# A change to a kernel

A Trainium2 kernel in raw Bass. Each change is traced through the code before it is run; then its result is given, and at the end why.

## The inputs

From the reference program:

~~~python
kernel_name = 'mk_gnn_preln_d1_gnn_r32_a978c8'
~~~

The reference program's inputs, by name, type and shape:

~~~text
x: float32 [3125, 64]
src: int32 [100000]
dst: int32 [100000]
edge_attr_64: float32 [100000, 64]
L0_gnn_enc_node_w: float32 [64, 64]
L0_gnn_enc_node_b: float32 [64]
L0_gnn_enc_edge_w: float32 [64, 64]
L0_gnn_enc_edge_b: float32 [64]
L0_gnn_ln_g: float32 [4, 64]
L0_gnn_ln_b: float32 [4, 64]
L0_gnn_mlp1_w: float32 [4, 64, 128]
L0_gnn_mlp1_b: float32 [4, 128]
L0_gnn_mlp_ln_g: float32 [4, 128]
L0_gnn_mlp_ln_b: float32 [4, 128]
L0_gnn_mlp2_w: float32 [4, 128, 64]
L0_gnn_mlp2_b: float32 [4, 64]
L0_gnn_t: float32 [4]
~~~

## The kernel

This version passes the check below. Parts that the changes do not touch are left out, as marked.

~~~python
import concourse.bass as bass
from concourse import mybir
from contextlib import ExitStack
F32 = mybir.dt.float32
BF16 = mybir.dt.bfloat16
I32 = mybir.dt.int32
U32 = mybir.dt.uint32
ALU = mybir.AluOpType
ACT = mybir.ActivationFunctionType
AX = mybir.AxisListType
N, H, E, L = 3125, 64, 100000, 4
H2 = 2 * H
MSG_EPS, DEN_EPS, LN_EPS = 1e-07, 1e-16, 1e-05
ROUND = 12582912.0
FAR = -1.0e30
P = 128
SUB = 4
CH = P * SUB
NCH = 98
HALF = NCH * CH
HALF_AT = E - HALF
assert HALF_AT <= HALF and NCH % 2 == 0 and HALF_AT % SUB == 0
CUT_COL = (HALF_AT - 1) - (NCH - 1) * CH
assert 0 <= CUT_COL < CH
NP, NK = 125, 25
assert NP * NK == N
WIDTHS = (3, 4, 4, 4, 4, 4, 2)
GW = max(WIDTHS)
GROUPS = [(sum(WIDTHS[:j]), w) for j, w in enumerate(WIDTHS)]
assert sum(WIDTHS) == NK
NG = len(GROUPS)
ECOLS = E // NP
HB = 20
NHB = ECOLS // HB
assert NHB % 2 == 0 and NHB * HB == ECOLS and 2 * NHB <= NCH - 4
SB = 500
NSB = E // SB
assert NSB * SB == E
EMPTY_ROW = 2 * HALF
PRE = 2
RING = 4
USES = [len(range(b, NCH, RING)) for b in range(RING)]
NPAIR = NCH // 2
PRING = 7
PUSES = NPAIR // PRING
assert PUSES * PRING == NPAIR
PAHEAD = PRING - 1
M_STORES = ((NPAIR + 1) // 2, NPAIR // 2)
HOT_AT = 2
HOT_END = HOT_AT + 2 * NHB
assert HOT_END + 5 < NCH
def program(nc, x, src, dst, attr, enc_w, enc_b, edge_w, edge_b, ln_g, ln_b, w1, b1, g1, bb1, w2, b2, t, out):
    ctx = ExitStack()
    with ctx:
        ctx.enter_context(nc.allow_non_contiguous_dma(reason="columns of parameters"))
        def sb(name, shape, dt=F32):
            return ctx.enter_context(nc.sbuf_tensor(name, shape, dt))
        def pb(name, shape, dt=F32):
            return ctx.enter_context(nc.psum_tensor(name, shape, dt))
        def sem(name):
            return ctx.enter_context(nc.semaphore(name))
        z_rows = nc.dram_tensor("z_rows", (N, H), F32, kind="Internal").ap()
        sw_rows = nc.dram_tensor("sw_rows", (2 * HALF + 1, 2 * H), F32, kind="Internal").ap()
        max_cols = nc.dram_tensor("max_cols", (H, HALF), F32, kind="Internal").ap()
        attr_cols = nc.dram_tensor("attr_cols", (NPAIR, P, 2 * CH), F32, kind="Internal").ap()
        rank_of = nc.dram_tensor("rank_of", (E,), I32, kind="Internal").ap()
        src_sorted = nc.dram_tensor("src_sorted", (E, 1), I32, kind="Internal").ap()
        dst_sorted = nc.dram_tensor("dst_sorted", (E, 1), I32, kind="Internal").ap()
        attr_sorted = nc.dram_tensor("attr_sorted", (E, H), F32, kind="Internal").ap()
# ... lines 70 to 89 left out
        lng_now = sb("lng_now", [NP, H])
        lnb_now = sb("lnb_now", [NP, H])
# ... lines 92 to 97 left out
        def two(name, shape, dt=F32):
            return [sb(f"{name}{s}", shape, dt) for s in range(2)]
# ... lines 100 to 105 left out
        M = two("M", [P, 2 * CH + 1])
        S = two("S", [P, CH])
        W = two("W", [P, CH])
# ... lines 109 to 123 left out
        hres = sb("hres", [NP, NK, H])
# ... lines 125 to 133 left out
        rs2 = two("rs2_", [NP, GW])
# ... lines 135 to 187 left out
        pA = pb("pA", [P, CH])
        pH = pb("pH", [P, CH])
        pX = [pb(f"pX{s}", [P, CH]) for s in range(2)]
        pR = [pb(f"pR{s}", [P, CH]) for s in range(2)]
        pT = [pb(f"pT{s}", [P, CH]) for s in range(2)]
        def messages_bank(c, first_layer):
            return pX[c % 2] if first_layer else (pX + [pA])[c % 3]
        def falls_bank(c, first_layer):
            return pR[c % 2] if first_layer else (pR + [pH])[c % 3]
        par_in = sem("par_in")
        dst_in = sem("dst_in")
        x_loaded = sem("x_loaded")
        consts = sem("consts")
        dve_consts = sem("dve_consts")
        fall_ready, zero_stored = sem("fall_ready"), sem("zero_stored")
        src_in, src_f_ready, idx_tp, idx_ready = (sem(n) for n in ("src_in", "src_f_ready", "idx_tp", "idx_ready"))
        hot_in, hot_ready, hot_used, hist_done, cum_step, cum_mm = (sem(n) for n in ("hot_in", "hot_ready", "hot_used", "hist_done", "cum_step", "cum_mm"))
        seam_known, seam_k_known, rows_known = sem("seam_known"), sem("seam_k_known"), sem("rows_known")
        order_step, order_tp, order_known = sem("order_step"), sem("order_tp"), sem("order_known")
        block_in, block_seen, rank_summed, rank_mm, rank_ready, rank_stored, rank_base, rank_base_mm = (
            sem(n) for n in ("block_in", "block_seen", "rank_summed", "rank_mm", "rank_ready", "rank_stored", "rank_base", "rank_base_mm"))
        cols_in, move_in, move_ready, moved, move_free, resorted_in = (
            sem(n) for n in ("cols_in", "move_in", "move_ready", "moved", "move_free", "resorted_in"))
        enc_in, enc_tp, enc_sb, enc_mm, enc_out = (sem(n) for n in ("enc_in", "enc_tp", "enc_sb", "enc_mm", "enc_out"))
        z_linear, z_ready, z_stored = sem("z_linear"), sem("z_ready"), sem("z_stored")
        layer_par = sem("layer_par")
        attr_loaded = [sem(f"attr_loaded{s}") for s in range(2)]
        cols_loaded = [sem(f"cols_loaded{b}") for b in range(PRING)]
        cols_stored = [sem(f"cols_stored{b}") for b in range(PRING)]
        gathered = [sem(f"gathered{b}") for b in range(RING)]
        m_stored = [sem(f"m_stored{s}") for s in range(2)]
        sw_stored = [sem(f"sw_stored{s}") for s in range(2)]
        attr_tp = sem("attr_tp")
        attr_sb = sem("attr_sb")
        x_mm = sem("x_mm")
        r_done = sem("r_done")
        u_done = sem("u_done")
        u_ps_done = sem("u_ps_done")
        m_done = sem("m_done")
        d_done = sem("d_done")
        dm_done = sem("dm_done")
        um_done = sem("um_done")
        decay_done = sem("decay_done")
        ex_done = sem("ex_done")
        s_done = sem("s_done")
        rex_done = sem("rex_done")
        sw_done = sem("sw_done")
        back_tp = sem("back_tp")
        back_sb = sem("back_sb")
        seam_in, seam_max, seam_exp, seam_mean, seam_tp = (sem(n) for n in ("seam_in", "seam_max", "seam_exp", "seam_mean", "seam_tp"))
        node_in = [sem(f"node_in{j}") for j in range(NG)]
        agg_done = sem("agg_done")
        node_tp = sem("node_tp")
        node_t_sb = sem("node_t_sb")
        y_mm = sem("y_mm")
        sd1_done = sem("sd1_done")
        y_hat_done = sem("y_hat_done")
        hat_tp = sem("hat_tp")
        hid_done = sem("hid_done")
        o_mm = sem("o_mm")
        hres_done = sem("hres_done")
        sd2_done = sem("sd2_done")
        sum1_done, sum2_done = sem("sum1_done"), sem("sum2_done")
        out_ready, out_stored = sem("out_ready"), sem("out_stored")
        sp_passed, pool_passed, pe_passed, act_passed = (sem(f"{n}_passed") for n in ("sp", "pool", "pe", "act"))
        N_PAR = 2 + 9 + 4 + 2
        def done(turn):
            return turn + (1 + PRE)
        def value(engine, v):
            return v if isinstance(v, int) else engine.snap(v)
        def hot_at(n):
            return 400 + (n % 2) * 2 * HB
        def hot_batch(c):
            n, odd = divmod(c - HOT_AT, 2)
            return None if odd or not 0 <= n < NHB else n
        def attr_t(c):
            return attr_pair[(c // 2) % PRING][:, (c % 2) * CH:(c % 2 + 1) * CH]
        def edge_rows(ap, h, first):
            return ap[bass.ds(first, CH), :].rearrange("(p t) c -> p t c", t=SUB)
        block = ctx.enter_context(nc.Block())
        @block.sync
        def _(sp):
            sp.dma_start(x_in[:, :, :], x.rearrange("(p k) c -> p k c", k=NK)).then_inc(x_loaded, 16)
            def load_windows(table, signal):
                for h in range(2):
                    first = h * HALF_AT
                    sp.dma_start(dst_win[:, h, 1:], table[first:first + HALF].rearrange("(q j) -> q j", j=CH)).then_inc(signal, 16)
                    tail = table[first:first + HALF - CH].rearrange("(q j) -> q j", j=CH)
                    sp.dma_start(dst_win[1:NCH, h, 0:1], tail[:, CH - 1:CH]).then_inc(signal, 16)
                sp.dma_start(seam_dst[:, :], table[HALF_AT - 1:HALF_AT + 1][None, :].to_broadcast([H, 2])).then_inc(signal, 16)
            def load_src(table, signal):
                for h in range(2):
                    sp.dma_start(src_win[:, h, :], table[h * HALF_AT:h * HALF_AT + HALF].rearrange("(q j) -> q j", j=CH)).then_inc(signal, 16)
# ... lines 281 to 285 left out
            with sp.If(unsorted != 0):
                sp.sem_inc(rank_stored, 16)
                for sweep in range(2):
                    with sp.Fori(0, NSB) as b:
                        turn = sp.snap(b + sweep * NSB)
                        sp.wait_ge(block_seen, turn + 1)
                        sp.sem_inc(sp_passed, 1)
                        sp.dma_start(dst_all[:, :], dst[bass.ds(b * SB, SB)][None, :].to_broadcast([NP, SB])).then_inc(block_in, 16)
                        if sweep:
                            sp.wait_ge(rank_ready, b + 1)
                            sp.sem_inc(sp_passed, 1)
                            sp.dma_start(rank_of[bass.ds(b * SB, SB)][None, :], rank_row[:, :]).then_inc(rank_stored, 16)
                sp.wait_ge(rank_stored, 16 * (NSB + 1))
                sp.dma_start(rank_cols[:, :], rank_of.rearrange("(p c) -> p c", c=ECOLS)).then_inc(cols_in, 16)
                sp.dma_start(src_cols[:, :], src.rearrange("(p c) -> p c", c=ECOLS)).then_inc(cols_in, 16)
                with sp.Fori(0, ECOLS) as c:
                    sp.wait_ge(move_free, c + 1)
                    sp.sem_inc(sp_passed, 1)
                    sp.dma_start(move_attr[:, :], attr.rearrange("(p c) h -> p c h", c=ECOLS)[:, bass.ds(c, 1), :].rearrange("p o h -> p (o h)")).then_inc(move_in, 16)
                sp.wait_ge(move_free, ECOLS + 1)
# ... lines 306 to 311 left out
            def load_attr(table, c):
                for h in range(2):
                    sp.dma_start(attr_in[c % 2][:, :, h, :], edge_rows(table, h, h * HALF_AT + c * CH)).then_inc(attr_loaded[c % 2], 16)
            def load_cols(q):
                sp.dma_start(attr_pair[q % PRING][:, :], attr_cols[q, :, :]).then_inc(cols_loaded[q % PRING], 16)
            def store_m(g0, q):
                sp.wait_ge(m_done, done(g0 + 2 * q + 1))
                sp.dma_start(max_cols[:, 2 * q * CH:2 * (q + 1) * CH], M[q % 2][H:P, 1:2 * CH + 1]).then_inc(m_stored[q % 2], 16)
            def store_sw(g0, c):
                sp.wait_ge(back_sb, 2 * g0 + 2 * (c + 1 + PRE))
                sp.dma_start(sw_rows[2 * c * CH:2 * (c + 1) * CH, :].rearrange("(p e) c -> p (e c)", e=2 * SUB),
                             sw_out[c % 2][:, :, :, :, :].rearrange("p h t s c -> p (h t s c)")).then_inc(sw_stored[c % 2], 16)
# ... lines 324 to 342 left out
            def store_z(j):
                k0, w = GROUPS[j]
                sp.dma_start(z_rows.rearrange("(p k) c -> p k c", k=NK)[:, k0:k0 + w, :], z[:, k0:k0 + w, :]).then_inc(z_stored, 16)
            for j in range(NG):
                sp.wait_ge(enc_out, j + 1)
# ... lines 348 to 353 left out
            def next_layer(g0):
                for c in range(NCH):
                    if c % 2 == 0:
                        sp.wait_ge(x_mm, done(g0 + (c - 1)))
                        load_cols((c // 2 + PAHEAD) % NPAIR)
                    if c >= 2:
                        store_sw(g0, c - 2)
            def end_layer(l, g0, seam_at, seam_row, seam_chunk):
# ... lines 362 to 384 left out
                for j in range(NG):
                    sp.wait_ge(z_ready, zg + (j + 1))
                    sp.sem_inc(sp_passed, 1)
                    store_z(j)
# ... lines 389 to 394 left out
            for j, (k0, w) in enumerate(GROUPS):
                sp.wait_ge(out_ready, j + 1)
                sp.dma_start(out.rearrange("(p k) c -> p k c", k=NK)[:, k0:k0 + w, :], x_in[:, k0:k0 + w, :]).then_inc(out_stored, 16)
            sp.wait_ge(z_stored, 16 * NG * (L + 1))
            for b in range(PRING):
                sp.wait_ge(cols_loaded[b], 16 * ((L - 1) * PUSES + (1 if b < PAHEAD else 0)))
            sp.wait_ge(out_stored, 16 * NG)
        @block.gpsimd
        def _(pool):
# ... lines 404 to 417 left out
            with pool.If(unsorted != 0):
                pool.sem_inc(move_free, 1)
                with pool.Fori(0, ECOLS) as c:
                    pool.wait_ge(move_in, c * 16 + 16)
                    pool.wait_ge(move_ready, c + 1)
                    pool.sem_inc(pool_passed, 1)
                    for table, rows in ((attr_sorted, move_attr), (src_sorted, move_src), (dst_sorted, move_dst)):
                        pool.indirect_dma_start(table, bass.IndirectOffsetOnAxis(move_rank[:, :].bitcast(U32), 0),
# ... lines 426 to 429 left out
            def layer(l, first_layer=False):
                pool.wait_ge(z_stored, l * (16 * NG) + 16 * NG)
                pool.sem_inc(pool_passed, 1)
                g0 = value(pool, l * NCH)
                for c in range(NCH):
                    if c >= RING or not first_layer:
                        pool.wait_ge(x_mm, done(g0 + (c - RING)))
                        pool.sem_inc(pool_passed, 1)
                    for h in range(2):
                        for t4 in range(SUB):
                            pool.indirect_dma_start(
                                zsrc[c % RING][:, t4, h, :], None, z_rows,
                                bass.IndirectOffsetOnAxis(idx_all[:, h, t4, c:c + 1].bitcast(U32), 0)).then_inc(gathered[c % RING], 16)
                if first_layer:
                    pool.wait_ge(zero_stored, 16)
                    pool.wait_ge(rows_known, 1)
                for s in range(2):
                    pool.wait_ge(sw_stored[s], l * (8 * NCH) + 8 * (NCH + 2))
                pool.sem_inc(pool_passed, 1)
                for j, (k0, w) in enumerate(GROUPS):
                    for k in range(k0, k0 + w):
                        pool.indirect_dma_start(
                            node_sw[:, k, :, :].rearrange("p s c -> p (s c)"), None, sw_rows,
                            bass.IndirectOffsetOnAxis(row_idx[:, k:k + 1].bitcast(U32), 0)).then_inc(node_in[j], 16)
            layer(0, first_layer=True)
            with pool.Fori(1, L) as l:
                layer(l)
        @block.scalar
        def _(act):
            for h in range(2):
                rows = slice(h * H, h * H + H)
                act.dma_start(edge_b2[rows, :], edge_b[:, None]).then_inc(par_in, 16)
            act.dma_start(t_all[:, :], t[None, :].to_broadcast([P, L])).then_inc(par_in, 16)
            act.dma_start(enc_wb[0:H, :], enc_w).then_inc(par_in, 16)
            act.dma_start(enc_wb[H:H + 1, :], enc_b[None, :]).then_inc(par_in, 16)
            act.dma_start(w1b[0:H, :, :], w1.rearrange("l c n -> c l n")).then_inc(par_in, 16)
            act.dma_start(w1b[H:H + 1, :, :], b1[None, :, :]).then_inc(par_in, 16)
            act.dma_start(w2_all[:, :, :], w2.rearrange("l c n -> c l n")).then_inc(par_in, 16)
            act.dma_start(g1_all[:, :], g1.rearrange("l c -> c l")).then_inc(par_in, 16)
            act.dma_start(bb1_all[:, :], bb1.rearrange("l c -> c l")).then_inc(par_in, 16)
            for all_, dram in ((lng_all, ln_g), (lnb_all, ln_b)):
                act.dma_start(all_[:, 0:L - 1, :], dram[None, 1:L, :].to_broadcast([NP, L - 1, H])).then_inc(par_in, 16)
                act.dma_start(all_[:, L - 1:L, :], dram[None, 0:1, :].to_broadcast([NP, 1, H])).then_inc(par_in, 16)
            act.dma_start(b2_all[:, :, :], b2[None, :, :].to_broadcast([NP, L, H])).then_inc(par_in, 16)
            act.wait_ge(dve_consts, 1)
            for h in range(2):
                rows = slice(h * H, h * H + H)
                act.dma_start(edge_w2[rows, rows], edge_w).then_inc(par_in, 16)
            act.wait_ge(enc_in, 1)
            act.activation(scr2[:, :], scr[:, :], ACT.Sqrt, bias=eps_col[0:NP, :]).then_inc(enc_in, 1)
            for j, (k0, w) in enumerate(GROUPS):
                act.wait_ge(enc_tp, j + 1)
                if j >= 2:
# ... lines 483 to 494 left out
            def layer(l, first_layer=False):
                act.wait_ge(layer_par, l + 1)
                g0, q0 = value(act, l * NCH), value(act, l * (NCH // 2))
                def attr_to_sb(c):
                    act.wait_ge(attr_tp, done(c))
                    q = c // 2
                    if q >= PRING and c % 2 == 0:
                        act.wait_ge(cols_stored[q % PRING], 16 * (q // PRING))
                        act.wait_ge(x_mm, done(2 * (q - PRING) + 1))
                    act.activation(attr_t(c), pA[:, :], ACT.Copy).then_inc(attr_sb, 1)
                def messages(c):
                    s = c % 2
                    act.wait_ge(x_mm, done(g0 + c))
                    act.wait_ge(rex_done, done(g0 + (c - 2)))
                    act.activation(r[s][:, :], messages_bank(c, first_layer)[:, :], ACT.Relu, bias=edge_b2[:, :]).then_inc(r_done, 1)
                    act.wait_ge(r_done, done(g0 + c))
                    act.activation(u[s][:, :], r[s][:, :], ACT.Copy, scale=t_now[:, 0:1]).then_inc(u_done, 1)
                    act.activation(messages_bank(c, first_layer)[:, :], r[s][:, :], ACT.Copy, scale=t_now[:, 0:1]).then_inc(u_ps_done, 1)
                def exps(c):
                    act.wait_ge(dm_done, done(g0 + c))
                    act.activation(decay[c % 2][:, :], falls_bank(c, first_layer)[:, :], ACT.Exp).then_inc(decay_done, 1)
                    act.wait_ge(um_done, done(g0 + c))
                    act.activation(messages_bank(c, first_layer)[:, :], messages_bank(c, first_layer)[:, :], ACT.Exp).then_inc(ex_done, 1)
                def copy_out(c):
                    act.wait_ge(sw_stored[c % 2], q0 * 16 + (c // 2 + 1) * 16)
                    act.wait_ge(back_tp, done(g0 + c))
                    for b in range(2):
                        act.activation(sw_out[c % 2][:, :, 2 * b:2 * b + 2, :, :].rearrange("p h t s c -> p (t s) h c"),
                                       pT[b][:, :].rearrange("p (a h c) -> p a h c", a=4, h=2), ACT.Copy).then_inc(back_sb, 1)
                def hot_numbers(n):
                    if n >= 1:
                        act.wait_ge(hot_used, n)
                    act.activation(pH[0:NP, hot_at(n):hot_at(n) + 2 * HB].rearrange("p (s c) -> p s c", s=2),
                                   hi_lo[:, :, n * HB:(n + 1) * HB], ACT.Copy).then_inc(hot_in, 1)
# ... lines 529 to 531 left out
                for c in range(NCH):
# ... lines 533 to 537 left out
                    exps(c)
                    if first_layer and hot_batch(c) is not None:
                        hot_numbers(hot_batch(c))
                copy_out(NCH - 1)
                act.wait_ge(seam_max, l + 1)
                act.activation(seam_e[:, :], seam_m[:, :], ACT.Exp).then_inc(seam_exp, 1)
                act.activation(set_sqrt[:, :], eps_col[0:1, :], ACT.Sqrt)
                G0 = value(act, l * NG)
                def to_sb(j):
                    act.wait_ge(node_tp, done(G0 + j))
                    act.wait_ge(y_mm, done(G0 + (j - 2)))
                    w = GROUPS[j][1]
                    act.activation(node_t[j % 2][0:H, 0:w * NP], (pA, pH)[j % 2][0:H, 0:w * NP], ACT.Copy).then_inc(node_t_sb, 1)
                def deviation1(j):
                    act.wait_ge(y_mm, done(G0 + j))
                    w = GROUPS[j][1]
                    for k in range(w):
                        last = act.activation(sq1[j % 2][:, k, :], pX[j % 2][0:NP, k * H2:(k + 1) * H2], ACT.Square,
                                              accum_out=sum1[j % 2][:, k:k + 1])
                    last.then_inc(sum1_done, 1)
                    act.wait_ge(sum1_done, G0 + (j + 1))
                    act.activation(sd1[j % 2][:, 0:w], sum1[j % 2][:, 0:w], ACT.Sqrt, bias=eps_col[0:NP, :],
                                   scale=1.0 / H2).then_inc(sd1_done, 1)
                def deviation2(j):
                    act.wait_ge(hres_done, done(G0 + j))
                    k0, w = GROUPS[j]
                    for k in range(w):
                        last = act.activation(sq2[j % 2][:, k, :], hres[:, k0 + k, :], ACT.Square,
                                              accum_out=sum2[j % 2][:, k:k + 1])
                    last.then_inc(sum2_done, 1)
                    act.wait_ge(sum2_done, G0 + (j + 1))
                    act.activation(sd2[j % 2][:, 0:w], sum2[j % 2][:, 0:w], ACT.Sqrt, bias=eps_col[0:NP, :],
                                   scale=1.0 / H).then_inc(sd2_done, 1)
                def hidden(j):
                    act.wait_ge(hat_tp, done(G0 + j))
                    act.wait_ge(o_mm, done(G0 + (j - 2)))
                    w = GROUPS[j][1]
                    act.activation(hid_t[j % 2][:, 0:w * NP], pT[j % 2][:, 0:w * NP], ACT.Relu,
                                   bias=bb1_now[:, :], scale=g1_now[:, :]).then_inc(hid_done, 1)
                def relu_z(j):
                    act.wait_ge(z_linear, G0 + (j + 1))
                    act.sem_inc(act_passed, 1)
                    k0, w = GROUPS[j]
                    act.activation(z[:, k0:k0 + w, :], z[:, k0:k0 + w, :], ACT.Relu).then_inc(z_ready, 1)
                to_sb(0)
                deviation1(0)
                to_sb(1)
                for j in range(NG + 1):
                    if j < NG:
                        hidden(j)
                    if j + 1 < NG:
                        deviation1(j + 1)
                    if j + 2 < NG:
                        to_sb(j + 2)
                    if j >= 1:
                        deviation2(j - 1)
                    if j >= 2:
                        relu_z(j - 2)
                relu_z(NG - 1)
            layer(0, first_layer=True)
            with act.Fori(1, L) as l:
                layer(l)
        @block.tensor
        def _(pe):
            pe.wait_ge(consts, 8)
            pe.wait_ge(dve_consts, 5)
            pe.wait_ge(par_in, 16 * N_PAR)
            for j, (k0, w) in enumerate(GROUPS):
                pe.wait_ge(enc_in, 3)
                if j >= 2:
                    pe.wait_ge(enc_sb, j - 1)
                for k in range(w):
                    last = pe.transpose((pA, pH)[j % 2][0:H, k * NP:(k + 1) * NP], xn[:, k0 + k, :], ident[0:NP, 0:NP])
                last.then_inc(enc_tp, 1)
                pe.wait_ge(enc_sb, j + 1)
                if j >= 2:
                    pe.wait_ge(enc_out, j - 1)
                for k in range(w):
                    last = pe.matmul(pX[j % 2][0:NP, k * H:(k + 1) * H], node_t[j % 2][:, k * NP:(k + 1) * NP],
                                     enc_wb[:, :], start=True, stop=True)
                last.then_inc(enc_mm, 1)
                if j == 0:
                    pe.wait_ge(order_step, 1)
# ... lines 621 to 637 left out
            for h in range(2):
                for t4 in range(SUB):
                    last = pe.transpose(pR[h][:, t4 * NCH:(t4 + 1) * NCH], drops[:, h, t4:CH:SUB], ident[0:NCH, 0:NCH])
                last.then_inc(idx_tp, 1)
            def layer(l, first_layer=False):
                g0 = value(pe, l * NCH)
                if first_layer:
                    pe.wait_ge(enc_out, NG)
                    pe.wait_ge(fall_ready, 1)
                    pe.wait_ge(idx_ready, 2)
                else:
                    pe.wait_ge(z_ready, l * NG)
                    pe.sem_inc(pe_passed, 1)
                banks = 2 if first_layer else 3
                def attr_to_channels(c):
                    pe.wait_ge(attr_loaded[c % 2], 32 * (c // 2 + 1))
                    if c >= 1:
                        pe.wait_ge(attr_sb, c)
                    for t4 in range(SUB):
                        last = pe.transpose(pA[:, t4:CH:SUB], attr_in[c % 2][:, t4, :, :].rearrange("p h c -> p (h c)"), ident[:, :])
                    last.then_inc(attr_tp, 1)
                def falls(c):
                    pe.wait_ge(decay_done, done(g0 + (c - banks)))
                    for h in range(2):
                        pe.matmul(falls_bank(c, first_layer)[h * H:(h + 1) * H, :], chunk_sel[:, c:c + 1].to_broadcast([NCH, H]), fall_sb[:, h, :],
                                  start=True, stop=True)
                def add_edges(c):
                    if first_layer:
                        pe.wait_ge(attr_sb, c + 1)
                    else:
                        pe.wait_ge(cols_loaded[(c // 2) % PRING], value(pe, (l - 1) * (16 * PUSES)) + 16 * (c // 2 // PRING + 1))
                    pe.wait_ge(sw_done, done(g0 + (c - banks)))
                    pe.matmul(messages_bank(c, first_layer)[:, :], edge_w2[:, :], attr_t(c), start=True, stop=False, skip_group_check=True)
                def add_nodes(c):
                    pe.wait_ge(gathered[c % RING], value(pe, l * (128 * USES[c % RING])) + 128 * (c // RING + 1))
                    for t4 in range(SUB):
                        last = pe.matmul(messages_bank(c, first_layer)[:, t4:CH:SUB], zsrc[c % RING][:, t4, :, :].rearrange("p h c -> p (h c)"), ident[:, :],
                                         start=False, stop=(t4 == SUB - 1), skip_group_check=True)
                    last.then_inc(x_mm, 1)
                def back(c):
                    pe.wait_ge(sw_done, done(g0 + c))
                    for b in range(2):
                        pe.wait_ge(back_sb, 2 * g0 + 2 * c + (2 * PRE + b - 1))
                        for t4 in range(2 * b, 2 * b + 2):
                            for n, scanned in enumerate((S, W)):
                                at = ((t4 % 2) * 2 + n) * P
                                last = pe.transpose(pT[b][:, at:at + P], scanned[c % 2][:, t4:CH:SUB], ident[:, :])
                    last.then_inc(back_tp, 1)
                hist_mm = dict(skip_group_check=True)
                def count_nodes(n):
                    pe.wait_ge(hot_ready, n + 1)
                    for col in range(HB):
                        last = pe.matmul(pH[0:NP, 0:NK], hot_hi[n % 2][:, col, :], hot_lo[n % 2][:, col, :],
                                         start=False, stop=False, **hist_mm)
                    last.then_inc(hot_used, 1)
                if first_layer:
                    attr_to_channels(0)
# ... lines 695 to 739 left out
                pe.sem_inc(pe_passed, 1)
                pe.matmul(pT[0][0:NP, 0:H], seam_agg[:, 2:3].to_broadcast([H, NP]), ident[0:H, 0:H], start=True, stop=True).then_inc(seam_tp, 1)
                G0 = value(pe, l * NG)
                def to_channels(j):
                    k0, w = GROUPS[j]
                    pe.wait_ge(agg_done, done(G0 + j))
                    pe.wait_ge(node_t_sb, done(G0 + (j - 2)))
                    pe.sem_inc(pe_passed, 1)
                    for k in range(w):
                        last = pe.transpose((pA, pH)[j % 2][0:H, k * NP:(k + 1) * NP], agg[j % 2][:, k, :], ident[0:NP, 0:NP])
                    last.then_inc(node_tp, 1)
                def linear1(j):
                    k0, w = GROUPS[j]
                    pe.wait_ge(node_t_sb, done(G0 + j))
                    pe.wait_ge(y_hat_done, done(G0 + (j - 2)))
                    for k in range(w):
                        last = pe.matmul(pX[j % 2][0:NP, k * H2:(k + 1) * H2], node_t[j % 2][:, k * NP:(k + 1) * NP],
                                         w1_now[:, :], start=True, stop=True)
                    last.then_inc(y_mm, 1)
                def hat_to_channels(j):
                    k0, w = GROUPS[j]
                    pe.wait_ge(y_hat_done, done(G0 + j))
                    if j >= 2:
                        pe.wait_ge(hid_done, done(G0 + (j - 2)))
                    for k in range(w):
                        last = pe.transpose(pT[j % 2][:, k * NP:(k + 1) * NP], y_hat[j % 2][:, k, :], ident[0:NP, 0:NP])
                    last.then_inc(hat_tp, 1)
                def linear2(j):
                    k0, w = GROUPS[j]
                    pe.wait_ge(hid_done, done(G0 + j))
                    pe.wait_ge(hres_done, done(G0 + (j - 2)))
                    for k in range(w):
                        at = pR[j % 2][0:NP, k * H:(k + 1) * H]
                        last = pe.matmul(at, hid_t[j % 2][:, k * NP:(k + 1) * NP], w2_now[:, :], start=True, stop=True)
                    last.then_inc(o_mm, 1)
                to_channels(0)
                linear1(0)
# ... lines 777 to 788 left out
        def _(dve):
# ... lines 790 to 822 left out
            for j, (k0, w) in enumerate(GROUPS):
                dve.wait_ge(enc_mm, j + 1)
                last = v.tensor_copy(z[:, k0:k0 + w, :], pX[j % 2][0:NP, 0:w * H].rearrange("p (k c) -> p k c", c=H))
                last.then_inc(enc_out, 1)
                if j == 0:
                    dve.wait_ge(order_tp, 1)
                    v.tensor_reduce(drop_flag[:, :], pT[0][0:1, 0:NCH], AX.X, ALU.max)
                    dve.drain()
                    v.tensor_copy(unsorted_i[:, :], drop_flag[:, :]).then_inc(order_known, 1)
            dve.wait_ge(enc_out, NG)
            v.memset(hres[:, :, :], 0.0)
            for s in range(2):
# ... lines 835 to 839 left out
            with dve.If(unsorted != 0):
# ... lines 841 to 865 left out
                with dve.Fori(0, NSB) as b:
# ... lines 867 to 870 left out
                    for k in range(NK):
# ... lines 872 to 875 left out
                        v.tensor_copy(next_rank[:, k:k + 1], nth[:, SB - 1:SB])
                        v.tensor_tensor(is_node[:, :], is_node[:, :], nth[:, :], ALU.mult)
                        dve.drain()
                        v.tensor_tensor(rank_part[:, :], rank_part[:, :], is_node[:, :], ALU.add)
# ... lines 880 to 898 left out
            for h in range(2):
                dve.wait_ge(idx_tp, h + 1)
                v.tensor_copy(idx_all[:, h, :, :], pR[h][:, 0:SUB * NCH].rearrange("p (t q) -> p t q", q=NCH)).then_inc(idx_ready, 1)
            v.tensor_scalar(fall_sb[:, :, :], dst_d[:, :, :], FAR, None, ALU.mult).then_inc(fall_ready, 1)
            v.tensor_tensor(seam_fall[:, :], seam_dst[:, 0:1], seam_dst[:, 1:2], ALU.not_equal)
            dve.drain()
            v.tensor_scalar(seam_fall[:, :], seam_fall[:, :], FAR, None, ALU.mult)
            v.tensor_copy(dst_f[:, :], dst_cols[:, :])
            dve.drain()
            v.tensor_scalar(hi_f, dst_f[:, :], 1.0 / NK, -(NK // 2) / NK, ALU.mult, ALU.add)
            dve.drain()
            v.tensor_scalar(hi_f, hi_f, ROUND, None, ALU.add)
            dve.drain()
            v.tensor_scalar(hi_f, hi_f, -ROUND, None, ALU.add)
            dve.drain()
            v.scalar_tensor_tensor(out=hi_lo[:, 1, :], in0=hi_f, scalar=-float(NK), in1=dst_f[:, :], op0=ALU.mult, op1=ALU.add)
            dve.drain()
            dve.wait_ge(par_in, 16 * N_PAR)
            for counter in (m_done, d_done, dm_done, um_done, s_done, rex_done, sw_done, agg_done, y_hat_done, hres_done):
                dve.sem_inc(counter, PRE)
            for mean, weight, n in ((w1_mean, w1b, H2), (w2_mean, w2_all, H), (b2_mean, b2_all, H)):
                v.tensor_reduce(mean[:, :], weight[:, :, :], AX.X, ALU.add)
                dve.drain()
                v.tensor_scalar(mean[:, :], mean[:, :], 1.0 / n, None, ALU.mult)
                dve.drain()
                v.tensor_tensor(weight[:, :, :], weight[:, :, :], mean[:, :, None].to_broadcast(list(weight.shape)), ALU.subtract)
            dve.drain()
            def layer(l, seam_k_at=None, seam_cols=None):
                first_layer = seam_k_at is None
                one = bass.ds(l, 1)
                v.tensor_copy(t_now[:, :], t_all[:, one])
                v.tensor_copy(w1_now[:, :], w1b[:, one, :].rearrange("p o n -> p (o n)"))
                v.tensor_copy(w2_now[:, :], w2_all[:, one, :].rearrange("p o n -> p (o n)"))
                v.tensor_copy(g1_now[:, :], g1_all[:, one])
                v.tensor_copy(bb1_now[:, :], bb1_all[:, one])
                v.tensor_copy(lng_now[:, :], lng_all[:, one, :].rearrange("p o n -> p (o n)"))
                v.tensor_copy(lnb_now[:, :], lnb_all[:, one, :].rearrange("p o n -> p (o n)"))
                dve.drain().then_inc(layer_par, 1)
                g0, q0 = value(dve, l * NCH), value(dve, l * (NCH // 2))
                def running_max(c):
                    q, at = c // 2, (c % 2) * CH
                    falls, msg, m = falls_bank(c, first_layer), messages_bank(c, first_layer), M[q % 2]
                    if at == 0:
                        m_last = M[(q - 1) % 2][:, 2 * CH:2 * CH + 1]
                        v.tensor_copy(m[:, 0:1], m_last)
                        if first_layer:
                            dve.wait_ge(m_stored[q % 2], 16 * (q // 2 + 1))
                        elif q < 2:
                            dve.wait_ge(m_stored[q], 16 * (M_STORES[q] + 1))
                    else:
                        m_last = m[:, at:at + 1]
                    dve.wait_ge(u_done, done(g0 + c))
                    v.tensor_tensor_scan(m[:, at + 1:at + CH + 1], falls[:, :], u[c % 2][:, :], m_last, ALU.add, ALU.max).then_inc(m_done, 1)
                    dve.wait_ge(m_done, done(g0 + c))
                    v.tensor_tensor(falls[:, :], falls[:, :], m[:, at:at + CH], ALU.add).then_inc(d_done, 1)
                    if not first_layer:
                        v.tensor_copy(kept_max[:, c:c + 1], m[:, bass.ds(seam_cols[c % 2], 1)])
                    dve.wait_ge(d_done, done(g0 + c))
                    v.tensor_tensor(falls[:, :], falls[:, :], m[:, at + 1:at + CH + 1], ALU.subtract).then_inc(dm_done, 1)
                    dve.wait_ge(u_ps_done, done(g0 + c))
                    v.tensor_tensor(msg[:, :], msg[:, :], m[:, at + 1:at + CH + 1], ALU.subtract).then_inc(um_done, 1)
                def running_sums(c):
                    s, s1 = c % 2, (c - 1) % 2
                    msg = messages_bank(c, first_layer)
                    dve.wait_ge(decay_done, done(g0 + c))
                    dve.wait_ge(ex_done, done(g0 + c))
                    dve.wait_ge(sw_done, done(g0 + (c - 1)))
                    dve.wait_ge(back_tp, done(g0 + (c - 2)))
                    v.tensor_tensor_scan(S[s][:, :], decay[s][:, :], msg[:, :], S[s1][:, CH - 1:CH], ALU.mult, ALU.add).then_inc(s_done, 1)
                    dve.wait_ge(s_done, done(g0 + c))
                    v.tensor_tensor(msg[:, :], r[s][:, :], msg[:, :], ALU.mult).then_inc(rex_done, 1)
                    dve.wait_ge(rex_done, done(g0 + c))
                    v.tensor_tensor_scan(W[s][:, :], decay[s][:, :], msg[:, :], W[s1][:, CH - 1:CH], ALU.mult, ALU.add).then_inc(sw_done, 1)
                def node_one_hots(n):
                    if n >= 2:
                        dve.wait_ge(hot_used, n - 1)
                    dve.wait_ge(hot_in, n + 1)
                    hi, lo = pH[0:NP, hot_at(n):hot_at(n) + HB], pH[0:NP, hot_at(n) + HB:hot_at(n) + 2 * HB]
                    v.tensor_tensor(hot_hi[n % 2][:, :, :], hi[:, :, None].to_broadcast([NP, HB, NP]),
                                    count_b[:, None, 0:NP].to_broadcast([NP, HB, NP]), ALU.is_equal)
                    v.tensor_tensor(hot_lo[n % 2][:, :, :], lo[:, :, None].to_broadcast([NP, HB, NK]),
                                    count_b[:, None, 0:NK].to_broadcast([NP, HB, NK]), ALU.is_equal).then_inc(hot_ready, 1)
                def node_ends_1():
                    dve.wait_ge(hist_done, 1)
                    v.tensor_copy(hist[:, :], pH[0:NP, 0:NK])
                    dve.drain()
                    v.tensor_reduce(hist_sum[:, :], hist[:, :], AX.X, ALU.add).then_inc(cum_step, 1)
                    v.memset(scr[:, :], 0.0)
                    dve.drain()
                    v.tensor_tensor_scan(cum[:, :], hist[:, :], scr[:, :], 0.0, ALU.add, ALU.add)
                    v.tensor_scalar(has_edges[:, :], hist[:, :], 0.0, None, ALU.is_gt)
                def node_ends_2():
                    dve.wait_ge(cum_mm, 1)
                    dve.drain()
                    v.tensor_scalar(cum[:, :], cum[:, :], pH[0:NP, 64:65], None, ALU.add)
                    dve.drain()
                    v.tensor_scalar(scr[:, :], cum[:, :], float(HALF_AT), 1e9, ALU.is_le, ALU.mult)
                    dve.drain()
                    v.tensor_tensor(scr[:, :], scr[:, :], cum[:, :], ALU.add)
                    dve.drain()
                    v.tensor_reduce(seam_col[:, :], scr[:, :], AX.X, ALU.min).then_inc(cum_step, 1)
                def whole(out_ap, in_ap, n):
                    v.tensor_scalar(out_ap, in_ap, 1.0 / n, -(n - 1) / (2 * n), ALU.mult, ALU.add)
                    dve.drain()
                    v.tensor_scalar(out_ap, out_ap, ROUND, None, ALU.add)
                    dve.drain()
                    v.tensor_scalar(out_ap, out_ap, -ROUND, float(n), ALU.add, ALU.mult)
                    dve.drain()
# ... lines 1007 to 1043 left out
                def node_ends_4():
                    dve.wait_ge(cum_mm, 3)
                    v.tensor_reduce(seam_k[:, :], pH[0:1, 256:256 + NP], AX.X, ALU.max).then_inc(seam_k_known, 1)
# ... lines 1047 to 1073 left out
                dve.wait_ge(seam_exp, l + 1)
                v.tensor_scalar(seam_sw1[:, :], seam_sw1[:, :], seam_e[:, 1:2], None, ALU.mult)
                dve.drain()
                for n, scanned in enumerate((S, W)):
                    v.scalar_tensor_tensor(out=seam_sw[:, n:n + 1], in0=scanned[last_s][0:H, CUT_COL:CUT_COL + 1],
                                           scalar=seam_e[:, 0:1], in1=seam_sw1[:, n:n + 1], op0=ALU.mult, op1=ALU.add)
                dve.drain()
                v.tensor_scalar(seam_agg[:, 0:1], seam_sw[:, 0:1], DEN_EPS, None, ALU.add)
                v.scalar_tensor_tensor(out=seam_agg[:, 1:2], in0=seam_sw[:, 0:1], scalar=MSG_EPS, in1=seam_sw[:, 1:2], op0=ALU.mult, op1=ALU.add)
                dve.drain()
                v.reciprocal(seam_agg[:, 0:1], seam_agg[:, 0:1])
                dve.drain()
                v.tensor_tensor(seam_agg[:, 2:3], seam_agg[:, 0:1], seam_agg[:, 1:2], ALU.mult).then_inc(seam_mean, 1)
                dve.wait_ge(seam_tp, l + 1)
                v.tensor_scalar(seam_add[:, :], pT[0][0:NP, 0:H], seam_p[:, 0:1], None, ALU.mult)
                dve.drain()
                z_seam = z[:, bass.ds(seam_k_at, 1), :].rearrange("p o c -> p (o c)")
                v.tensor_tensor(z_seam, z_seam, seam_add[:, :], ALU.add)
                dve.drain()
                G0 = value(dve, l * NG)
                def aggregate(j):
                    k0, w = GROUPS[j]
                    ks = slice(k0, k0 + w)
                    dve.wait_ge(node_in[j], l * (16 * w) + 16 * w)
                    dve.wait_ge(node_tp, done(G0 + (j - 2)))
                    a = agg[j % 2][:, 0:w, :]
                    v.reciprocal(rden[:, 0:w, :], node_sw[0:NP, ks, 0, :])
                    dve.drain()
                    v.tensor_tensor(a, node_sw[0:NP, ks, 1, :], rden[:, 0:w, :], ALU.mult)
                    dve.drain()
                    v.scalar_tensor_tensor(out=a, in0=a, scalar=MSG_EPS, in1=z[:, ks, :], op0=ALU.add, op1=ALU.add).then_inc(agg_done, 1)
                def norm1(j):
                    w = GROUPS[j][1]
                    dve.wait_ge(sd1_done, done(G0 + j))
                    dve.wait_ge(hat_tp, done(G0 + (j - 2)))
                    v.reciprocal(rs1[j % 2][:, 0:w], sd1[j % 2][:, 0:w])
                    dve.drain()
                    v.tensor_tensor(y_hat[j % 2][:, 0:w, :], pX[j % 2][0:NP, 0:w * H2].rearrange("p (k c) -> p k c", c=H2),
                                    rs1[j % 2][:, 0:w, None].to_broadcast([NP, w, H2]), ALU.mult).then_inc(y_hat_done, 1)
                def residual(j):
                    k0, w = GROUPS[j]
                    ks = slice(k0, k0 + w)
                    dve.wait_ge(o_mm, done(G0 + j))
                    v.tensor_tensor(hres[:, ks, :], pR[j % 2][0:NP, 0:w * H].rearrange("p (k c) -> p k c", c=H), hres[:, ks, :],
                                    ALU.add).then_inc(hres_done, 1)
                def norm2(j):
                    k0, w = GROUPS[j]
                    ks = slice(k0, k0 + w)
                    dve.wait_ge(sd2_done, done(G0 + j))
                    v.reciprocal(rs2[j % 2][:, 0:w], sd2[j % 2][:, 0:w])
                    dve.drain()
                    for k in range(w):
                        v.scalar_tensor_tensor(out=z[:, k0 + k, :], in0=hres[:, k0 + k, :], scalar=rs2[j % 2][:, k:k + 1],
                                               in1=lng_now[:, :], op0=ALU.mult, op1=ALU.mult)
                    dve.drain()
                    v.tensor_tensor(z[:, ks, :], z[:, ks, :], lnb_now[:, None, :].to_broadcast([NP, w, H]), ALU.add).then_inc(z_linear, 1)
                aggregate(0)
                aggregate(1)
                norm1(0)
                aggregate(2)
                for j in range(NG + 1):
                    if j >= 1:
                        residual(j - 1)
                    if j + 1 < NG:
                        norm1(j + 1)
                    if j >= 2:
                        norm2(j - 2)
                    if j + 3 < NG:
                        aggregate(j + 3)
                norm2(NG - 1)
                dve.drain()
                return seam_k_at, seam_cols
            seam_k_at, seam_cols = layer(0)
            with dve.Fori(1, L) as l:
                layer(l, seam_k_at, seam_cols)
            for j, (k0, w) in enumerate(GROUPS):
                ks = slice(k0, k0 + w)
                dve.wait_ge(z_ready, NG * (L - 1) + j + 1)
                v.tensor_tensor(x_in[:, ks, :], x_in[:, ks, :], z[:, ks, :], ALU.add).then_inc(out_ready, 1)
_INS = ['x', 'src', 'dst', 'edge_attr_64', 'L0_gnn_enc_node_w', 'L0_gnn_enc_node_b', 'L0_gnn_enc_edge_w', 'L0_gnn_enc_edge_b',
        'L0_gnn_ln_g', 'L0_gnn_ln_b', 'L0_gnn_mlp1_w', 'L0_gnn_mlp1_b', 'L0_gnn_mlp_ln_g', 'L0_gnn_mlp_ln_b',
        'L0_gnn_mlp2_w', 'L0_gnn_mlp2_b', 'L0_gnn_t']
def kernel(**inputs):
# ... lines 1157 to 1162 left out
    for name in _INS:
        a = _np.ascontiguousarray(inputs[name])
        arrays[f"in_{name}_dram"] = a
        args.append(nc.dram_tensor(f"in_{name}_dram", a.shape, _mybir.dt.from_np(a.dtype), kind="ExternalInput").ap())
    args.append(nc.dram_tensor("out_0_dram", (N, H), _mybir.dt.float32, kind="ExternalOutput").ap())
# ... lines 1168 to 1171 left out
~~~

## The check

Each version is built for the chip and then run in the instruction-level simulator with its race detector on. The run must end, and the outputs must be finite and agree with the reference within bounds. A version can fail by a data race, a semaphore race, a deadlock, NaN or inf, wrong values, a read of memory that it has not written, or a refusal by the build. The simulator fills memory that was never written with NaN and refuses most reads of bytes that still belong to an earlier tile.

## Change 1, to the kernel above

~~~diff
--- before.py
+++ after.py
@@ -209,7 +209,7 @@
         cols_in, move_in, move_ready, moved, move_free, resorted_in = (
             sem(n) for n in ("cols_in", "move_in", "move_ready", "moved", "move_free", "resorted_in"))
         enc_in, enc_tp, enc_sb, enc_mm, enc_out = (sem(n) for n in ("enc_in", "enc_tp", "enc_sb", "enc_mm", "enc_out"))
-        z_linear, z_ready, z_stored = sem("z_linear"), sem("z_ready"), sem("z_stored")
+        z_scaled, z_linear, z_ready, z_stored = sem("z_scaled"), sem("z_linear"), sem("z_ready"), sem("z_stored")
         layer_par = sem("layer_par")
         attr_loaded = [sem(f"attr_loaded{s}") for s in range(2)]
         cols_loaded = [sem(f"cols_loaded{b}") for b in range(PRING)]
@@ -249,7 +249,7 @@
         sd2_done = sem("sd2_done")
         sum1_done, sum2_done = sem("sum1_done"), sem("sum2_done")
         out_ready, out_stored = sem("out_ready"), sem("out_stored")
-        sp_passed, pool_passed, pe_passed, act_passed = (sem(f"{n}_passed") for n in ("sp", "pool", "pe", "act"))
+        sp_passed, pool_passed, pe_passed, act_passed, dve_passed = (sem(f"{n}_passed") for n in ("sp", "pool", "pe", "act", "dve"))
         N_PAR = 2 + 9 + 4 + 2
         def done(turn):
             return turn + (1 + PRE)
@@ -451,6 +451,15 @@
                         pool.indirect_dma_start(
                             node_sw[:, k, :, :].rearrange("p s c -> p (s c)"), None, sw_rows,
                             bass.IndirectOffsetOnAxis(row_idx[:, k:k + 1].bitcast(U32), 0)).then_inc(node_in[j], 16)
+                G0 = value(pool, l * NG)
+                for j, (k0, w) in enumerate(GROUPS):
+                    group = z[:, k0:k0 + w, :]
+                    pool.wait_ge(z_scaled, G0 + (j + 1))
+                    pool.sem_inc(pool_passed, 1)
+                    pool.tensor_tensor(group, group, lnb_now[:, None, :].to_broadcast([NP, w, H]), ALU.add).then_inc(z_linear, 1)
+                    pool.wait_ge(z_linear, G0 + (j + 1))
+                    pool.sem_inc(pool_passed, 1)
+                    pool.tensor_scalar_max(group, group, 0.0).then_inc(z_ready, 1)
             layer(0, first_layer=True)
             with pool.Fori(1, L) as l:
                 layer(l)
@@ -574,11 +583,6 @@
                     w = GROUPS[j][1]
                     act.activation(hid_t[j % 2][:, 0:w * NP], pT[j % 2][:, 0:w * NP], ACT.Relu,
                                    bias=bb1_now[:, :], scale=g1_now[:, :]).then_inc(hid_done, 1)
-                def relu_z(j):
-                    act.wait_ge(z_linear, G0 + (j + 1))
-                    act.sem_inc(act_passed, 1)
-                    k0, w = GROUPS[j]
-                    act.activation(z[:, k0:k0 + w, :], z[:, k0:k0 + w, :], ACT.Relu).then_inc(z_ready, 1)
                 to_sb(0)
                 deviation1(0)
                 to_sb(1)
@@ -591,9 +595,6 @@
                         to_sb(j + 2)
                     if j >= 1:
                         deviation2(j - 1)
-                    if j >= 2:
-                        relu_z(j - 2)
-                relu_z(NG - 1)
             layer(0, first_layer=True)
             with act.Fori(1, L) as l:
                 layer(l)
@@ -932,6 +933,9 @@
                 v.tensor_copy(g1_now[:, :], g1_all[:, one])
                 v.tensor_copy(bb1_now[:, :], bb1_all[:, one])
                 v.tensor_copy(lng_now[:, :], lng_all[:, one, :].rearrange("p o n -> p (o n)"))
+                if not first_layer:
+                    dve.wait_ge(z_linear, value(dve, l * NG))
+                    dve.sem_inc(dve_passed, 1)
                 v.tensor_copy(lnb_now[:, :], lnb_all[:, one, :].rearrange("p o n -> p (o n)"))
                 dve.drain().then_inc(layer_par, 1)
                 g0, q0 = value(dve, l * NCH), value(dve, l * (NCH // 2))
@@ -1123,10 +1127,9 @@
                     v.reciprocal(rs2[j % 2][:, 0:w], sd2[j % 2][:, 0:w])
                     dve.drain()
                     for k in range(w):
-                        v.scalar_tensor_tensor(out=z[:, k0 + k, :], in0=hres[:, k0 + k, :], scalar=rs2[j % 2][:, k:k + 1],
-                                               in1=lng_now[:, :], op0=ALU.mult, op1=ALU.mult)
-                    dve.drain()
-                    v.tensor_tensor(z[:, ks, :], z[:, ks, :], lnb_now[:, None, :].to_broadcast([NP, w, H]), ALU.add).then_inc(z_linear, 1)
+                        last = v.scalar_tensor_tensor(out=z[:, k0 + k, :], in0=hres[:, k0 + k, :], scalar=rs2[j % 2][:, k:k + 1],
+                                                      in1=lng_now[:, :], op0=ALU.mult, op1=ALU.mult)
+                    last.then_inc(z_scaled, 1)
                 aggregate(0)
                 aggregate(1)
                 norm1(0)
~~~

### Trace

1. The diff in order.
   - Two semaphores are new: `z_scaled` and `dve_passed`.
   - Pool's `layer` gains, for each of the seven groups, a wait on `z_scaled`, an in-place add of `lnb_now` to z with an increment of `z_linear`, a wait on it, and an in-place max with 0 that increments `z_ready`.
   - ACT loses `relu_z` and its three uses.
   - DVE's layer head gains a wait on `z_linear` before it rewrites `lnb_now`, in looped layers only.
   - `norm2` loses its second drain and its add; its last scaling instruction increments `z_scaled`.

2. Counts. `GROUPS` has NG = 7 entries. DVE calls `norm2(0)` to `norm2(5)` at loop turns 2 to 7, then `norm2(6)`, so `z_scaled` gains 7 a layer.
   - Layer 0: Pool waits for 1 to 7, with G0 = 0.
   - Layer 2: G0 = 14, waits 15 to 21.
   - Layer 3: G0 = 21, waits 22 to 28.
   - `z_linear` and `z_ready` each rise once per group, only on Pool, and end at 28.
   - PE waits `z_ready` at l*7 (7, 14, 21). DVE's tail waits 21 + j + 1, so 22 to 28.

   Each threshold is reached by one engine's increments in one order. A different increment meeting a wait is excluded on the printed lines.

3. Operands on Pool. z, `lnb_now` and the group slice are SBUF fp32 on partitions 0 to 124, with shapes [125, w, 64]. The broadcast AP is the one DVE used. No operand is in PSUM, which the Trainium skill forbids to GpSimd. The skill lists elementwise `TENSOR_TENSOR` on that engine, each core keeping its own 16 partitions. `tensor_scalar_max(group, group, 0.0)` is a builder name not otherwise printed here; its operands are legal, and the name alone remains a small doubt.

4. Does Pool read scaled z too early? The w scalings write separate columns `z[:, k0 + k, :]`, and only the last increments `z_scaled`. For j = 1, w = 4: four instructions, one increment. Could the last finish before the first has written? VectorE is strict FIFO, and the Trainium skill says its next instruction does not start until the pipe empties, though it warns that this does not make a later DVE read safe without a semaphore. Here the reader is another engine behind the semaphore of the last equally shaped writer, the form `node_one_hots` already uses for `hot_hi` and `hot_lo`. Ordered on those grounds.

5. Pool's max reads what its add wrote. `pool.wait_ge(z_linear, G0 + (j + 1))` stands between them, and the add carries that increment, so completion is waited for. This is also the wait needed between Pool instructions in SBUF.

6. The removed drain. What follows the scalings on DVE? After `norm2(0)` at turn 2 comes `aggregate(5)`, which reads z group 5, not group 0, and writes `rden` and agg. Then `residual(2)` touches hres group 2. `rs2[0]` is rewritten by `norm2(2)` only after the drain inside `norm2(1)`. After `norm2(6)` the printed `dve.drain()` before the return stands, so rewriting `lng_now` in the next layer comes behind it.

7. Removed waits on ACT. Formerly `relu_z(j-2)` waited on `z_linear` before `deviation2(j)`, which rewrites `sd2[j % 2]`, still read by DVE's `norm2(j-2)`. Is that write-after-read now open? Take j = 2: `deviation2(2)` waits `hres_done` for 2. `residual(2)` runs at DVE turn 3; `norm2(0)`, whose reciprocal reads `sd2[0]`, runs at turn 2 with a drain after the reciprocal. So `hres_done` cannot reach that count before the read has ended. Middle, j = 4: `residual(4)` at turn 5, `norm2(2)` at turn 4. Last, j = 6: `residual(6)` at turn 7, `norm2(4)` at turn 6. The existing wait carries the order. `sq2` and `sum2` are touched by ACT only on the printed lines.

8. `lnb_now` between layers. Pool's add of layer l-1 reads it; DVE rewrites it at the head of layer l. The new wait asks `z_linear` >= l*7: at l = 1 that is 7, after all seven adds of layer 0; at l = 3 it is 21. In layer 0 nothing has read it yet, and its write, then the layer drain, precede `z_scaled`. Read and rewrite are both covered.

9. Could that wait hang? DVE has issued all seven scalings before reaching it. Pool needs `node_in` gathers issued earlier in its own stream, then `z_scaled`, then its own `z_linear`. Pool's next gathers wait on `z_stored`, which SP gives after `z_ready`. DVE's `aggregate` waits on `node_in`, which Pool issues before it ever waits on `z_scaled`. No circle appears; SP's order inside `end_layer` is partly left out, but its printed `z_ready` wait keeps its count.

10. Other readers and writers of z.
   - `store_z` waits `z_ready`, now given by the max itself.
   - The next seam add waits `seam_tp`, from a PE that passed `z_ready` >= l*7; it follows all maxes.
   - The next `aggregate` waits `node_in`, issued by Pool after its maxes and after `z_stored`.
   - Pool's overwrite of group j comes after `aggregate(j)`, earlier than `norm2(j)` on DVE.
   - The next layer's overwrite by `norm2` follows `aggregate`, whose `node_in` stands behind `z_stored`, so the old store has read.

11. PSUM banks at the layer boundary. PE begins layer l after `z_ready` = l*7. The seventh max follows `norm2(6)`, which waited on `sd2_done`, given by ACT's last `deviation2`; hence ACT's reads of pX and pT and DVE's of pX and pR are over. PE starting into those banks meets no live reader. ACT's own next layer waits on `layer_par`, given after DVE's drain.

12. Values. The scaling, the bias add and the max with zero compute the former result in the former order, so relu is kept. The new instructions add no reciprocal or other source of NaN.

13. Weighing. The riskiest access is ACT's rewrite of `sd2[j % 2]` without `relu_z`; `act.wait_ge(hres_done, done(G0 + j))` closes it, as `residual(j)` follows the drained reciprocal of `norm2(j-2)`. Next is `lnb_now`, closed by `dve.wait_ge(z_linear, value(dve, l * NG))`. What remains is the builder's acceptance of `tensor_scalar_max` on Pool and the partly unseen `end_layer`. The forecast is a pass.

Verdict before the run: it passes the check (chance of passing: 88 in 100).

### Result

The version passed the check.

## Why change 1 passed

A near version failed with a data race:

~~~text
RaceCondition: Single-core race (core 0)
WRITE(lnb_now) without proper synchronization with prior op READ(lnb_now) which is Pool instruction #823, but this WRITE is only synchronized with Pool instructions through #13.
Prior Instruction I-4988 :  PL TensorTensor out=[dt.float32@z_set:[[1600, 125], [1, 192]]] in=[dt.float32@z_set:[[1600, 125], [1, 192]], dt.float32@lnb_now_set:[[64, 125], [0, 3], [1, 64]]] op=AluOpType.add  update:S[z_linear]++1
Current Instruction I-21464 : DVE TensorCopy out=[dt.float32@lnb_now_set:[[64, 125], [1, 64]]] in=[dt.float32@lnb_all_set:R[DVE_tmp_21465][[256, 125], [1, 64]]] 
~~~

From that version to this one:

~~~diff
--- before.py
+++ after.py
@@ -250,5 +250,5 @@
         sum1_done, sum2_done = sem("sum1_done"), sem("sum2_done")
         out_ready, out_stored = sem("out_ready"), sem("out_stored")
-        sp_passed, pool_passed, pe_passed, act_passed = (sem(f"{n}_passed") for n in ("sp", "pool", "pe", "act"))
+        sp_passed, pool_passed, pe_passed, act_passed, dve_passed = (sem(f"{n}_passed") for n in ("sp", "pool", "pe", "act", "dve"))
         N_PAR = 2 + 9 + 4 + 2
         def done(turn):
@@ -934,4 +934,7 @@
                 v.tensor_copy(bb1_now[:, :], bb1_all[:, one])
                 v.tensor_copy(lng_now[:, :], lng_all[:, one, :].rearrange("p o n -> p (o n)"))
+                if not first_layer:
+                    dve.wait_ge(z_linear, value(dve, l * NG))
+                    dve.sem_inc(dve_passed, 1)
                 v.tensor_copy(lnb_now[:, :], lnb_all[:, one, :].rearrange("p o n -> p (o n)"))
                 dve.drain().then_inc(layer_par, 1)
~~~

The place most easily broken is `lnb_now` between layers. In the kernel before the change DVE both added `lnb_now` to z in `norm2` and rewrote it at the next layer's head, with `dve.drain()` before `return seam_k_at, seam_cols`, so reader and writer were on one engine. The change moves the reader to Pool, and a DVE drain does not wait for Pool.

The line that keeps it right is `dve.wait_ge(z_linear, value(dve, l * NG))`. Each Pool add carries `.then_inc(z_linear, 1)`, seven a layer, so the wait asks 7, 14 and 21 at l = 1, 2 and 3: every add of the layers before has completed.

The near version lacks that wait and the `dve_passed` increment. Its message names this pair: a Pool TensorTensor reading `lnb_now` with update `S[z_linear]++1`, and a DVE TensorCopy writing it from `lnb_all` at a register offset, as in the looped layers. The read's width of 192 is 3 × 64, which fits only group 0, the one group of width 3. The writer was synchronized with Pool only through #13; the read is #823.

The rule comes from the message: a write must be synchronized with an earlier read on another engine. The overview page also calls engines independent until a semaphore joins them. Whether the `dve_passed` increment was needed by itself is not run.

On a chip. No chip run of this version is shown, and a pass in the simulator leaves that open.

The trace in hindsight. The forecast was right. Step 8 decided it; step 13 ranked `sd2` above `lnb_now`, the pair that the near version raced on.

False words:
- Step 1, "its three uses": two calls of `relu_z` were removed, making seven runs a layer.
- Step 4, "does not start until the pipe empties": the VectorE page adds that a next op that is not held starts earlier. And `node_one_hots` is not a case of equally shaped writers: `hot_hi` has NP columns, `hot_lo` NK.
- Step 5, "the wait needed": too wide of Pool instructions in general; these two use the same `group`, so here a wait or an explicit drain is needed.
- Step 7, "waits `hres_done` for 2": `done(G0 + 2)` is 5 in layer 0; the ordering found stands.
- Step 9, "before it ever waits on `z_scaled`": true only within a layer; in layer 1 Pool has waited in layer 0.

The pass settles the doubt over `tensor_scalar_max` on Pool, and for this build the partly unseen `end_layer` that steps 9 and 13 left open.

To carry over. When a read of a buffer refreshed every layer moves to another engine, check that the refresh waits for that engine's last read, since a drain on the writing engine does not cover it.
